# A change to a kernel

A Trainium2 kernel in raw Bass. Each change is traced through the code before it is run; then its result is given, and at the end why.

## The inputs

From the reference program:

~~~python
kernel_name = 'mk_decoder_preln_d2_seqx_r4_0a6ac5'
~~~

The reference program's inputs, by name, type and shape:

~~~text
x: float32 [8, 512, 256]
ctx_1024: float32 [8, 64, 256]
mask_BxSxS2_ff0: float32 [8, 512, 64]
L0_attn_w_attn: float32 [768, 256]
L0_attn_w_proj: float32 [256, 256]
L0_xattn_wq: float32 [256, 256]
L0_xattn_bq: float32 [256]
L0_xattn_wk: float32 [256, 256]
L0_xattn_bk: float32 [256]
L0_xattn_wv: float32 [256, 256]
L0_xattn_bv: float32 [256]
L0_xattn_wo: float32 [256, 256]
L0_xattn_bo: float32 [256]
L0_ffn_w_router: float32 [256]
L0_ffn_W_qkv: float32 [768, 256]
L0_ffn_W_out: float32 [256, 256]
L0_ffn_g1: float32 [256]
L0_ffn_g2: float32 [256]
L0_ffn_W1: float32 [682, 256]
L0_ffn_W2: float32 [682, 256]
L0_ffn_W3: float32 [256, 682]
L1_attn_qkv_w: float32 [768, 256]
L1_attn_proj_w: float32 [256, 256]
L1_attn_proj_b: float32 [256]
L1_attn_q_norm_w: float32 [16]
L1_attn_k_norm_w: float32 [16]
L1_xattn_WQ_w: float32 [256, 256]
L1_xattn_WQ_b: float32 [256]
L1_xattn_WK_w: float32 [256, 256]
L1_xattn_WK_b: float32 [256]
L1_xattn_WV_w: float32 [256, 256]
L1_xattn_WV_b: float32 [256]
L1_xattn_WO_w: float32 [256, 256]
L1_xattn_WO_b: float32 [256]
L1_ffn_w_up: float32 [8, 1024, 256]
L1_ffn_w_down: float32 [8, 256, 1024]
L1_ffn_b_up: float32 [8, 1024]
L1_ffn_b_down: float32 [8, 256]
L1_ffn_w_router: float32 [8, 256]
~~~

## The kernel

This version passes the check below. Parts that the changes do not touch are left out, as marked.

~~~python
from contextlib import ExitStack
import numpy as np
import concourse.bass as bass
from concourse import mybir
F32 = mybir.dt.float32
BF16 = mybir.dt.bfloat16
I32 = mybir.dt.int32
U32 = mybir.dt.uint32
ALU = mybir.AluOpType
ACT = mybir.ActivationFunctionType
AX = mybir.AxisListType.X
P = 128
B, S, D, H = 8, 512, 256, 16
HD = D // H
TT = S // P
KD = D // P
NG, GH = 4, 4
# ... lines 18 to 20 left out
KROWS = ROWS + 3
# ... lines 22 to 24 left out
def wait(eng, sem, value):
    if not isinstance(value, int) or value > 0:
        eng.wait_ge(sem, value)
def hold(eng, sem, value, passed):
    if not isinstance(value, int):
        eng.wait_ge(sem, value)
        eng.sem_inc(passed)
    elif value > 0:
        eng.wait_ge(sem, value)
def make_constants(nc, c):
    made = nc.alloc_semaphore("constants_made")
    with nc.Block() as block:
        @block.gpsimd
        def _(pool):
            pool.memset(c.ident[:], 0.0).then_inc(made, 1)
            pool.memset(c.causal_kq[:], 0.0).then_inc(made, 1)
# ... lines 41 to 49 stand in the diff
                               pattern=[[1, P]], channel_multiplier=-1).then_inc(made, 1)
            pool.affine_select(out=c.causal_qk[:], in_=c.causal_qk[:], compare_op=ALU.is_ge, fill=NEG, base=0,
                               pattern=[[-1, P]], channel_multiplier=1).then_inc(made, 1)
# ... lines 53 to 63 stand in the diff
    made = []
    def sem(what):
        s = nc.alloc_semaphore(f"{name}_{what}")
        made.append(s)
        return s
    with ExitStack() as ctx:
        def sb(what, shape, dt=F32):
            return ctx.enter_context(nc.sbuf_tensor(f"{name}_{what}", shape, dt))
        def ps(what, shape, dt=F32):
            return ctx.enter_context(nc.psum_tensor(f"{name}_{what}", shape, dt))
# ... lines 74 to 77 left out
        mean_var = sb("mean_var", [P, TT, 2])
        var_eps = sb("var_eps", [P, TT])
        rstd = sb("rstd", [P, TT])
        xn = sb("xn", [P, TT, D])
# ... lines 82 to 110 left out
        ready = sem("ready")
        pool_passed, dve_passed, sp_passed = sem("pool_passed"), sem("dve_passed"), sem("sp_passed")
        loaded = sem("loaded")
        x_loaded = [sem(f"x_loaded{b}") for b in range(B)] if x_in is not None else None
        scaled = sem("scaled")
        ln_stats, ln_aggr, ln_eps, ln_rstd, ln_done = (sem(s) for s in ("ln_stats", "ln_aggr", "ln_eps", "ln_rstd", "ln_done"))
        xt_full, xt_copied = sem("xt_full"), sem("xt_copied")
# ... lines 118 to 138 left out
        with nc.Block() as block:
            @block.sync
            def _(sp):
                def load_x(b):
                    sp.dma_start(c.x[:, b], x_in[b].rearrange("(t p) d -> p t d", p=P)).then_inc(x_loaded[b], 16)
# ... lines 144 to 154 left out
                def stack(b, g):
# ... lines 156 to 163 left out
                    rows = slice((g % 2) * 64, (g % 2) * 64 + 64)
                    for stk, item, which in ((q_stack, 2 * half, Q_PART), (k_stack, 2 * half + 1, K_PART)):
                        for r, part in enumerate(which):
                            sp.dma_start(stk[HD * r:HD * r + HD, GH * g:GH * g + GH, :],
                                         scratch[item, rows, part, :].rearrange("(h d) t -> d h t", d=HD)
                                         ).then_inc(stacked[g], 16)
                def place_shift(number, g):
                    hold(sp, shift_c, number, sp_passed)
                    for i in range(3):
                        sp.dma_start(q_stack[SHIFT + i:SHIFT + i + 1, GH * g:GH * g + GH, :],
                                     shift1[:, g % 2, i, :]).then_inc(shift_placed[g], 16)
                for g in range(NG):
# ... lines 176 to 183 stand in the diff
                        hold(sp, score_full, 64 * b + 16 * g + 16, sp_passed)
                        stack(b + 1, g)
# ... lines 186 to 193 stand in the diff
            def _(pool):
                pool.memset(values[:, :, :, HD:], 1.0).then_inc(ready, 1)
                pool.wait_ge(ready, 1)
                pool.memset(k_stack[SHIFT:KROWS], 1.0).then_inc(ready, 1)
                pool.wait_ge(ready, 2)
                if norm:
                    pool.memset(rms_eps[:], 1e-6).then_inc(ready, 1)
                pool.wait_ge(loaded, 16 * (5 if norm else 3))
                if norm:
                    pool.tensor_scalar(gains[:, 0:1], gains[:, 0:1], HD ** -0.5, None, ALU.mult).then_inc(scaled, 1)
                else:
                    pool.tensor_scalar(wqk[:, :, 0:D], wqk[:, :, 0:D], HD ** -0.5, None, ALU.mult).then_inc(scaled, 1)
                def layer_norm(b):
                    hold(pool, ln_aggr, 4 * b + 4, pool_passed)
                    pool.tensor_scalar(var_eps[:], mean_var[:, :, 1], 1e-5, None, ALU.add).then_inc(ln_eps, 1)
                    pool.wait_ge(ln_eps, b + 1)
                    pool.tensor_tensor(rstd[:], var_eps[:], c.minus_half[:, 0:TT], ALU.pow).then_inc(ln_rstd, 1)
                def square(b, i):
# ... lines 212 to 214 left out
                    pool.tensor_tensor(squares[:, i % 2], qk_raw[:, i], qk_raw[:, i], ALU.mult).then_inc(sq_done, 1)
# ... lines 216 to 218 left out
                def cut(b, i):
                    pool.wait_ge(part1_cut, 4 * b + i + 1)
                    pool.tensor_tensor(parts[:, i, 2], rest[:, i], parts[:, i, 1], ALU.subtract).then_inc(part2_cut, 1)
# ... lines 222 to 224 left out
                def shift(b, g):
# ... lines 226 to 229 left out
                    pool.tensor_tensor(shift1[:, g % 2, 2], shift_rest[:, g % 2], shift1[:, g % 2, 1],
                                       ALU.subtract).then_inc(shift_c, 1)
                def normalise(b, g):
                    pool.wait_ge(recip_done, 4 * b + g + 1)
                    wait(pool, e_full, 2 * b)
                    pool.tensor_tensor(o_norm[:, g], o_raw[:, g % 2], r_denom[:, g % 2], ALU.mult).then_inc(o_done, 1)
# ... lines 236 to 267 left out
            def _(act):
                act.preload_act_table_set("natural_log_exp_and_others")
                act.wait_ge(ready, 3 if norm else 2)
                def transposed(b):
                    for k in range(KD):
                        act.wait_ge(xt_full, 2 * b + k + 1)
# ... lines 274 to 364 left out
            def _(dve):
                def statistics(b):
# ... lines 367 to 371 left out
                    for t in range(TT):
# ... lines 373 to 376 left out
                        dve.bn_aggr(mean_var[:, t], stats[:, t]).then_inc(ln_aggr, 1)
                def layer_norm(b):
                    dve.wait_ge(ln_aggr, 4 * b + 4)
                    wait(dve, xt_full, 2 * b)
                    dve.wait_ge(ln_rstd, b + 1)
                    for t in range(TT):
                        dve.tensor_scalar(xn[:, t], xtile(b, t), mean_var[:, t, 0:1], rstd[:, t:t + 1],
                                          ALU.subtract, ALU.mult).then_inc(ln_done, 1)
# ... lines 385 to 432 left out
                def add(b):
                    for t in range(2):
                        dve.wait_ge(e_full, 2 * b + t + 1)
                        dst = c.x[:, b, 2 * t:2 * t + 2] if isinstance(b, int) else c.x[:, bass.ds(b, 1), 2 * t:2 * t + 2, :]
# ... lines 437 to 647 left out
def cross_attention(nc, c, name, w_q, w_k, w_v, w_o, bias_q, bias_k, bias_v, ctx_t, ctx_twice, mask_t=None):
    masked = mask_t is not None
    made = []
    S2 = ctx_t.shape[1] // B
    NP = H // 2
    def sem(what):
        s = nc.alloc_semaphore(f"{name}_{what}")
        made.append(s)
        return s
    with ExitStack() as ctx:
        def sb(what, shape, dt=F32):
            return ctx.enter_context(nc.sbuf_tensor(f"{name}_{what}", shape, dt))
        def ps(what, shape, dt=F32):
            return ctx.enter_context(nc.psum_tensor(f"{name}_{what}", shape, dt))
        wq, wk, wv = (sb(what, [P, KD, D]) for what in ("wq", "wk", "wv"))
        wo = sb("wo", [P, NG, D])
        bias = sb("bias", [P, 4])
# ... lines 665 to 668 left out
        mean_var = sb("mean_var", [P, TT, 2])
        var_eps = sb("var_eps", [P, TT])
        rstd = sb("rstd", [P, TT])
        xn = sb("xn", [P, TT, D])
# ... lines 673 to 696 left out
        ready, scaled = sem("ready"), sem("scaled")
        pool_passed, dve_passed, sp_passed = sem("pool_passed"), sem("dve_passed"), sem("sp_passed")
        loaded, ctx_loaded = sem("loaded"), sem("ctx_loaded")
        ln_stats, ln_aggr, ln_eps, ln_rstd, ln_done = (sem(s) for s in ("ln_stats", "ln_aggr", "ln_eps", "ln_rstd", "ln_done"))
        xt_full, xt_copied, qk_full = sem("xt_full"), sem("xt_copied"), sem("qk_full")
# ... lines 702 to 728 left out
        with nc.Block() as block:
            @block.sync
            def _(sp):
# ... lines 732 to 738 left out
                def load(b):
                    hold(sp, v_full, b, sp_passed)
                    src = ctx_twice[b] if isinstance(b, int) else ctx_twice[bass.ds(b, 1)].rearrange("o k p n -> (o k) p n")
# ... lines 742 to 816 left out
                def normalise(b, g):
                    pool.wait_ge(recip_done, 4 * b + g + 1)
                    wait(pool, e_full, 2 * b)
                    pool.tensor_tensor(o_norm[:, g], o_raw[:, g], r_denom[:, g], ALU.mult).then_inc(o_done, 1)
# ... lines 821 to 1125 left out
def mixture_of_depths(nc, c, w_router, w_qkv, w_o, gain1, gain2, w_1, w_2, w_3):
    made = []
    R = P
    SB = 2
    BS = B // SB
# ... lines 1131 to 1134 left out
    def sem(what):
        s = nc.alloc_semaphore(f"depths_{what}")
        made.append(s)
        return s
    with ExitStack() as ctx:
        def allocate(to):
            return (lambda what, shape, dt=F32: to.enter_context(nc.sbuf_tensor(f"depths_{what}", shape, dt)),
                    lambda what, shape, dt=F32: to.enter_context(nc.psum_tensor(f"depths_{what}", shape, dt)))
        sb, ps = allocate(ctx)
# ... lines 1144 to 1155 left out
        with ExitStack() as inner:
            sb1, ps1 = allocate(inner)
            router = sb1("router", [P, D])
            column = sb1("column", [P, P])
            before = sb1("before", [P, P])
            stats = sb1("stats", [P, TT, 6])
            mean_var = sb1("mean_var", [P, TT, 2])
            var_eps = sb1("var_eps", [P, TT])
            rstd = sb1("rstd", [P, TT])
# ... lines 1165 to 1176 left out
            ready, router_loaded = sem("ready"), sem("router_loaded")
            pool_passed, dve_passed = sem("pool_passed"), sem("dve_passed")
            ln_stats, ln_aggr, ln_eps, ln_rstd, ln_done = (sem(s) for s in ("ln_stats", "ln_aggr", "ln_eps", "ln_rstd", "ln_done"))
# ... lines 1180 to 1194 left out
            with nc.Block() as block:
# ... lines 1196 to 1207 left out
                def _(pool):
# ... lines 1209 to 1212 left out
                    pool.affine_select(out=before[:], in_=before[:], compare_op=ALU.is_gt, fill=0.0, base=0,
                                       pattern=[[-1, P]], channel_multiplier=1).then_inc(ready, 1)
# ... lines 1215 to 1239 left out
                def _(dve):
# ... lines 1241 to 1250 left out
                    def normalise(b, slot):
                        dve.wait_ge(ln_aggr, TT * b + TT)
                        wait(dve, chosen_full, b - 1)
                        wait(dve, h_added, b - 1)
                        dve.wait_ge(ln_rstd, b + 1)
                        for t in range(TT):
                            dve.tensor_scalar(h[:, slot, t], xtile(b, t), mean_var[:, t, 0:1], rstd[:, t:t + 1],
                                              ALU.subtract, ALU.mult).then_inc(ln_done, 1)
                        wait(dve, rows_full, b - 1)
                        wait(dve, counted, COUNTS * (b - 1))
                        wait(dve, scored, TT * b)
                        for t in range(TT):
                            dve.wait_ge(ln_done, TT * b + t + 1)
                            dve.scalar_tensor_tensor(product[:, t], h[:, slot, t], 1.0, router[:], ALU.mult, ALU.mult,
                                                     accum_out=score[:, slot, t:t + 1]).then_inc(scored, 1)
# ... lines 1266 to 1301 left out
                def _(pe):
                    def gather(b, slot):
                        pe.wait_ge(scored, TT * b + TT)
                        wait(pe, counted, COUNTS * (b - 1))
                        for t in range(TT):
                            last = pe.transpose(score_rows[:, slot, P * t:P * t + P], score[:, slot, t:t + 1].to_broadcast([P, P]), c.ident[:])
                        last.then_inc(rows_full, 1)
                        pe.wait_ge(picked, TT * b + TT)
                        wait(pe, back_copied, b - 1)
                        for t in range(TT):
                            last = pe.transpose(back_ps[:, slot, P * t:P * t + P], pick[:, slot, t], c.ident[:])
                        last.then_inc(back_full, 1)
                        wait(pe, sq_done, b - 1)
                        for t in range(TT):
                            last = pe.matmul(chosen_ps[:, slot, 0:D], pick[:, slot, t], h[:, slot, t], start=(t == 0), stop=(t == TT - 1))
                        last.then_inc(chosen_full, 1)
                    pairs(pe, gather)
        xT = sb("xT", [P, KD, S])
        rows = sb("rows", [P, BS, D])
# ... lines 1321 to 1337 left out
        constants, rms_done, rows_done, t_full, qk_full, v_full, v_copied = (
# ... lines 1339 to 1343 left out
        score_full, max_done, exp_done, sums_inverted, probs_scaled, turned, turned_copied = (
# ... lines 1345 to 1363 left out
        with nc.Block() as block:
# ... lines 1365 to 1461 left out
            def _(dve):
# ... lines 1463 to 1487 left out
                def attend(s):
                    for i in range(UNITS + 7):
# ... lines 1490 to 1499 left out
                        if 2 <= i <= UNITS + 1:
                            dve.wait_ge(turned, n - 1)
# ... lines 1502 to 1506 left out
                def feed_forward(s):
                    for f in range(FT):
# ... lines 1509 to 1511 left out
                        dve.tensor_tensor(gated[0:r, f], silu[0:r, f % 2], turned_ps[0:r, f % 2], ALU.mult).then_inc(gated_done, 1)
                    for i in range(BS + 1):
# ... lines 1514 to 1518 left out
                        if i >= 1:
                            q = BS * s + i - 1
                            for half in range(2):
                                dve.wait_ge(back_out, 2 * q + half + 1)
                                b = bank("back", s, 2 * (i - 1) + half)
                                dst = c.x[:, q, 2 * half:2 * half + 2]
                                dve.tensor_tensor(dst, general[:, b].rearrange("p (t d) -> p t d", t=2), dst, ALU.add).then_inc(general_read[b], 1)
# ... lines 1526 to 1539 left out
            def _(pe):
# ... lines 1541 to 1550 left out
                def turn(j):
                    pe.wait_ge(rows_done, BS * j + BS)
# ... lines 1553 to 1588 left out
                def turn_probs(n):
# ... lines 1590 to 1595 left out
                    last.then_inc(turned, 1)
# ... lines 1597 to 1666 left out
                attend(0)
                project(1)
                feed_forward(0)
                attend(1)
# ... lines 1671 to 1698 stand in the diff
        return s
    with ExitStack() as ctx:
        def sb(what, shape, dt=F32):
            return ctx.enter_context(nc.sbuf_tensor(f"experts_{what}", shape, dt))
        def ps(what, shape, dt=F32):
# ... lines 1704 to 1713 stand in the diff
        down_bias = sb("down_bias", [E, D])
        router = sb("router", [P, KD, E])
        stats = sb("stats", [P, NT, 6])
        mean_var = sb("mean_var", [P, NT, 2])
        var_eps = sb("var_eps", [P, NT])
        rstd = sb("rstd", [P, NT])
# ... lines 1720 to 1723 left out
        best, best2, place, place2, gap, odds, total, gate1, gate2 = (
            sb(what, [P, NT]) for what in ("best", "best2", "place", "place2", "gap", "odds", "total", "gate1", "gate2"))
        gates = sb("gates", [P, NT, E])
# ... lines 1727 to 1730 left out
        thresholds = sb("thresholds", [P, E, NT])
        filled_tiles = sb("filled_tiles", [P, E, NT])
        tiles = sb("tiles", [P, E])
        tile0 = sb("tile0", [P, E])
# ... lines 1735 to 1746 stand in the diff
        token_now = sb("token_now", [P, 2], U32)
        result = sb("result", [P, 2, D])
        up_ps = ps("up_ps", [P, 4, S])
        down_ps = ps("down_ps", [P, 2, S])
        turn_ps = ps("turn_ps", [P, 2, S])
        loaded, biases_loaded, weights_loaded = sem("loaded"), sem("biases_loaded"), sem("weights_loaded")
        ready, ln_stats, ln_aggr, ln_eps, ln_rstd, ln_done = (
            sem(s) for s in ("ready", "ln_stats", "ln_aggr", "ln_eps", "ln_rstd", "ln_done"))
# ... lines 1755 to 1761 stand in the diff
            sem(s) for s in ("bias_taken", "up_full", "gelu_done", "down_full", "weighted", "added"))
        sp_passed, dve_passed, pool_passed = sem("sp_passed"), sem("dve_passed"), sem("pool_passed")
        def tile_loop(eng, body):
            body(0, 0)
            body(1, 1)
            body(2, 0)
            with eng.Fori(1, (TILES - 3) // 2) as j:
                body(2 * j + 1, 1)
                body(2 * j + 2, 0)
        def expert_at(eng, i):
            cell = expert_of[0:1, i:i + 1] if isinstance(i, int) else expert_of[0:1, bass.ds(i, 1)]
            return eng.value_load(cell, min_val=0, max_val=E - 1)
# ... lines 1774 to 1780 stand in the diff
                sp.dma_start(router[:], w_router.rearrange("(k p) e -> p k e", p=P)).then_inc(loaded, 16)
                sp.dma_start(up_bias[:], b_up).then_inc(biases_loaded, 16)
# ... lines 1783 to 1807 stand in the diff
                for e in range(E):
                    pool.memset(count[:, :, e], float(e)).then_inc(ready, 1)
                pool.memset(ones[:], 1.0).then_inc(ready, 1)
                pool.memset(earlier[:], 1.0).then_inc(ready, 1)
# ... lines 1812 to 1836 stand in the diff
                    pool.indirect_dma_start(out=out.rearrange("b s d -> (b s) d"),
# ... lines 1838 to 1847 stand in the diff
                for b in range(B):
                    wait(act, logits_full, b - 1)
                    for k in range(KD):
                        act.wait_ge(xt_full, 2 * b + k + 1)
                        act.activation(xnT[:, b % 2, k], up_ps[:, (2 * b + k) % 4], ACT.Copy).then_inc(xt_copied, 1)
                act.wait_ge(logits_full, B)
                act.activation(logits[:].rearrange("p n e -> p (n e)"), down_ps[:, 0, 0:NT * E], ACT.Copy).then_inc(logits_copied, 1)
                act.wait_ge(routed, 12)
                act.activation(odds[:], gap[:], ACT.Exp).then_inc(odds_done, 1)
                for i in range(NT // 4):
                    act.wait_ge(gt_full, i + 1)
                    act.activation(gatesT[:, 4 * i:4 * i + 4].rearrange("e n p -> e (n p)"), up_ps[0:E, i % 4], ACT.Copy).then_inc(gt_copied, 1)
                act.preload_act_table_set("gelu_and_others")
                act.wait_ge(biases_loaded, 32)
                act.wait_ge(stored, 16 * B)
                act.wait_ge(routed, route_steps)
                def units(i, slot):
                    wait(act, gelu_done, UT * (i - 1))
                    act.activation(bias_now[:, slot], of(up_bias, expert_at(act, i)), ACT.Copy).then_inc(bias_taken, 1)
                    act.wait_ge(bias_taken, i + 1)
                    wait(act, down_full, i - 1)
                    for u in range(UT):
                        if u % 4 == 0:
                            act.wait_ge(up_full, 2 * i + u // 4 + 1)
                        act.activation(hidden[:, slot, u], up_ps[:, 2 * slot + u // 4, P * (u % 4):P * (u % 4) + P], ACT.Gelu,
                                       bias=bias_now[:, slot, u:u + 1]).then_inc(gelu_done, 1)
                tile_loop(act, units)
                units(TILES - 2, 1)
                units(TILES - 1, 0)
            @block.vector
            def _(dve):
                for b in range(B):
                    for t in range(TT):
                        dve.bn_stats(stats[:, TT * b + t], c.x[:, b, t]).then_inc(ln_stats, 1)
                for n in range(NT):
                    dve.wait_ge(ln_stats, n + 1)
# ... lines 1884 to 1897 stand in the diff
                def then(instruction):
                    nonlocal steps
                    steps += 1
                    instruction.then_inc(routed, 1)
                    dve.wait_ge(routed, steps)
                def pick(source, value, number, one_hot):
                    then(dve.tensor_reduce(value[:], source[:], AX, ALU.max))
                    then(dve.tensor_tensor(past[:], source[:], wide(value[:]), ALU.is_lt))
# ... lines 1906 to 1912 stand in the diff
                pick(logits, best2, place2, second)
                then(dve.tensor_tensor(gap[:], best2[:], best[:], ALU.subtract))
                assert steps == 12
                then(dve.tensor_tensor(chosen[:], first[:], second[:], ALU.add))
                dve.wait_ge(odds_done, 1)
                then(dve.tensor_scalar(total[:], odds[:], 1.0, None, ALU.add))
                then(dve.reciprocal(gate1[:], total[:]))
                then(dve.tensor_tensor(gate2[:], gate1[:], odds[:], ALU.mult))
                then(dve.tensor_tensor(gates[:], first[:], wide(gate1[:]), ALU.mult))
# ... lines 1922 to 1929 left out
                while span < NT:
                    then(dve.tensor_copy(running[:, 1 - at, 0:span], running[:, at, 0:span]))
                    then(dve.tensor_tensor(running[:, 1 - at, span:], running[:, at, span:], running[:, at, 0:NT - span], ALU.add))
                    at, span = 1 - at, 2 * span
                then(dve.tensor_tensor(position[:, 1:], position[:, 1:], running[:, at, 0:NT - 1], ALU.add))
                then(dve.tensor_tensor(filled_tiles[:], thresholds[:], running[:, at, NT - 1].unsqueeze(2).to_broadcast([P, E, NT]), ALU.is_lt))
                then(dve.tensor_reduce(tiles[:], filled_tiles[:], AX, ALU.add))
                for e in range(1, E):
                    then(dve.tensor_tensor(tile0[:, e:e + 1], tile0[:, e - 1:e], tiles[:, e - 1:e], ALU.add))
                then(dve.scalar_tensor_tensor(position[:], tile0[:].unsqueeze(1).to_broadcast([P, NT, E]), float(P), position[:], ALU.mult, ALU.add))
                for k, one_hot in enumerate((first, second)):
# ... lines 1941 to 1968 stand in the diff
                    dve.tensor_copy(tileT[:, slot], turn_ps[:, slot, 0:D].rearrange("p (k n) -> p k n", k=KD)).then_inc(turned_copied, 1)
                    e = expert_at(dve, i)
                    dve.tensor_copy(up_now[:, slot].rearrange("p k u -> p (k u)"), of(up, e)).then_inc(weights_copied, 1)
                def weigh(i, slot):
                    dve.wait_ge(down_full, i + 1)
                    dve.wait_ge(taken, 2 * i + 2)
                    wait(dve, added, 16 * (i - 1))
# ... lines 1976 to 1985 stand in the diff
                tile_loop(dve, tile)
                take(TILES - 1, 0)
                weigh(TILES - 2, 1)
                weigh(TILES - 1, 0)
            @block.tensor
            def _(pe):
                pe.wait_ge(loaded, 16)
                for b in range(B + 1):
                    if b < B:
                        pe.wait_ge(ln_done, TT * b + TT)
                        for k in range(KD):
# ... lines 1997 to 2000 left out
                            last.then_inc(xt_full, 1)
                    if b >= 1:
# ... lines 2003 to 2008 left out
                        last.then_inc(logits_full, 1)
# ... lines 2010 to 2012 left out
                pe.matmul(turn_ps[:, 0, 0:NT * E], ones[:], marks, start=True, stop=True).then_inc(ranks_full, 1)
                pe.wait_ge(routed, 19)
                for i in range(NT // 4):
                    wait(pe, gt_copied, i - 3)
                    for t in range(4):
                        last = pe.transpose(up_ps[0:E, i % 4, P * t:P * t + P], gates[:, 4 * i + t], c.ident[:])
# ... lines 2019 to 2032 stand in the diff
                    for k in range(KD):
                        last = pe.transpose(turn_ps[:, slot, P * k:P * k + P], tile_rows[:, slot, P * k:P * k + P], c.ident[:])
                    last.then_inc(turned, 1)
                def units(i, slot):
# ... lines 2037 to 2045 left out
                def output(i, slot):
                    e = expert_at(pe, i)
                    pe.wait_ge(gelu_done, UT * i + UT)
                    wait(pe, weighted, i - 1)
# ... lines 2050 to 2056 left out
                def tile(i, slot):
                    units(i + 1, 1 - slot)
                    turn(i + 2, slot)
                    output(i, slot)
# ... lines 2061 to 2064 left out
    nc.clear_and_free_semaphores(made)
    nc.all_engine_barrier()
class Shared:
    def __init__(self, nc, ctx):
        def sb(name, shape, dt=F32):
            return ctx.enter_context(nc.sbuf_tensor(name, shape, dt))
        self.x = sb("x_stream", [P, B, TT, D])
        self.ident = sb("ident", [P, P])
        self.ident_b = sb("ident_b", [P, P], BF16)
        self.causal_kq = sb("causal_kq", [P, P], BF16)
# ... lines 2075 to 2081 stand in the diff
        rows = np.zeros((NG, GH, 32, D), np.float32)
        rows[:, :, :HD] = w.reshape(NG, GH, HD, D)
        if bias is not None:
            rows[0, 0, HD] = bias
        return rows.reshape(NG, P, D)
# ... lines 2087 to 2117 left out
                    i["mask_t"] if masked else None)
STAGES = {
    "1": lambda nc, c, i: self_attention(nc, c, "self0", i["l0_qk"], i["l0_v"], i["l0_o"], True, x_in=i["x"]),
    "2": lambda nc, c, i: cross_stage(nc, c, "x0", i, False),
# ... lines 2122 to 2128 stand in the diff
        c = Shared(nc, ctx)
        constants_made = make_constants(nc, c)
        nc.clear_and_free_semaphores(constants_made)
        nc.all_engine_barrier()
# ... lines 2133 to 2147 left out
~~~

## The check

Each version is built for the chip and then run in the instruction-level simulator with its race detector on. The run must end, and the outputs must be finite and agree with the reference within bounds. A version can fail by a data race, a semaphore race, a deadlock, NaN or inf, wrong values, a read of memory that it has not written, or a refusal by the build. The simulator fills memory that was never written with NaN and refuses most reads of bytes that still belong to an earlier tile.

## Change 1, to the kernel above

~~~diff
--- before.py
+++ after.py
@@ -41,9 +41,7 @@
             pool.memset(c.causal_qk[:], 0.0).then_inc(made, 1)
             pool.memset(c.head_ones[:], 1.0).then_inc(made, 1)
             pool.memset(c.minus_half[:], -0.5).then_inc(made, 1)
-            pool.memset(c.slots.filling[:], 0.0).then_inc(made, 1)
-            pool.wait_ge(made, 6)
-            pool.memset(c.slots.filling[:, Slots.ID:Slots.ID + 1].bitcast(U32), Slots.NOBODY).then_inc(made, 1)
+            pool.wait_ge(made, 5)
             pool.affine_select(out=c.ident[:], in_=c.ident[:], compare_op=ALU.not_equal, fill=1.0, base=0,
                                pattern=[[-1, P]], channel_multiplier=1).then_inc(made, 1)
             pool.affine_select(out=c.causal_kq[:], in_=c.causal_kq[:], compare_op=ALU.is_ge, fill=NEG, base=0,
@@ -53,11 +51,11 @@
             view = c.head_ones[:].rearrange("p (h d) -> p h d", d=HD)
             pool.affine_select(out=view, in_=view, compare_op=ALU.is_ge, fill=0.0, base=0,
                                pattern=[[-HD, P // HD], [0, HD]], channel_multiplier=1).then_inc(made, 1)
-            pool.wait_ge(made, 11)
+            pool.wait_ge(made, 9)
             pool.affine_select(out=view, in_=view, compare_op=ALU.is_ge, fill=0.0, base=HD - 1,
                                pattern=[[HD, P // HD], [0, HD]], channel_multiplier=-1).then_inc(made, 1)
             pool.tensor_copy(c.ident_b[:], c.ident[:]).then_inc(made, 1)
-            pool.wait_ge(made, 13)
+            pool.wait_ge(made, 11)
     return [made]
 def self_attention(nc, c, name, w_qk, w_v, w_o, causal, norm_weights=None, x_in=None):
     norm = norm_weights is not None
@@ -176,8 +174,6 @@
                     stack(0, g)
                 place_shift(1, 0)
                 def sequence(b):
-                    if x_in is not None:
-                        c.slots.fill(sp, b)
                     for g in range(NG):
                         for group in ((1, 2), (), (3,), (4,))[g]:
                             place_shift(4 * b + group + 1, group % NG)
@@ -186,8 +182,6 @@
                 sequence(0)
                 with sp.Fori(1, B - 1) as b:
                     sequence(b)
-                if x_in is not None:
-                    c.slots.fill(sp, B - 1)
                 for g in (1, 2, 3):
                     place_shift(4 * (B - 1) + g + 1, g)
             @block.gpsimd
@@ -1671,28 +1665,15 @@
                 feed_forward(1)
     nc.clear_and_free_semaphores(made)
     nc.all_engine_barrier()
-class Slots:
-    E = 8
-    TILES = 2 * B * S // P + E - 1
-    FILLED = B * -(-TILES // B)
-    ID, GATES = D, D + 1
-    ROW = D + 1 + E
-    NOBODY = 1 << 20
-    def __init__(self, nc, ctx):
-        self.dram = nc.dram_tensor("expert_rows_dram", [self.FILLED, P, self.ROW], F32).ap()
-        self.filling = ctx.enter_context(nc.sbuf_tensor("filling", [P, self.ROW], F32))
-        self.filled = nc.alloc_semaphore("slots_filled")
-    def fill(self, sp, b):
-        n = self.FILLED // B
-        dst = self.dram[n * b:n * b + n] if isinstance(b, int) else self.dram[bass.ds(n * b, n)]
-        sp.dma_start(dst.rearrange("n p d -> p n d"), self.filling[:].unsqueeze(1).to_broadcast([P, n, self.ROW])).then_inc(self.filled, 16)
-def mixture_of_experts(nc, c, slots, w_router, w_up, b_up, w_down, b_down, out):
+def mixture_of_experts(nc, c, w_router, w_up, b_up, w_down, b_down, out):
     made = []
     E = w_up.shape[0]
     U = w_up.shape[2]
     UT = U // P
     NT = B * TT
-    TILES, ROW, ID, GATES = slots.TILES, slots.ROW, slots.ID, slots.GATES
+    TILES = 2 * B * S // P + E - 1
+    TABLE = TILES + 1
+    NOBODY = float(1 << 20)
     def sem(what):
         s = nc.alloc_semaphore(f"moe_{what}")
         made.append(s)
@@ -1704,10 +1685,10 @@
             return ctx.enter_context(nc.psum_tensor(f"experts_{what}", shape, dt))
         up = sb("up", [P, E, KD * U])
         down = sb("down", [P, E, UT * D])
-        ROUTING = 4
+        ROUTING = 6
         xn = down[:, 7].rearrange("p (s t d) -> p s t d", s=2, d=D)
         xnT = down[:, 6].rearrange("p (s k n) -> p s k n", s=2, n=S)
-        gatesT = down[0:E, 4:6].rearrange("e o (n p) -> e (o n) p", p=P)
+        gatesT = down[0:E, 6:8].rearrange("e o (n p) -> e (o n) p", p=P)
         up_now = c.x[:, 0:4].rearrange("p (s b) t d -> p s (b t d)", s=2).rearrange("p s (k u) -> p s k u", k=KD)
         hidden = c.x[:, 4:6].rearrange("p s t d -> p s (t d)").rearrange("p s (u n) -> p s u n", n=P)
         up_bias = sb("up_bias", [P, E, UT])
@@ -1735,12 +1716,22 @@
         position = sb("position", [P, NT, E])
         where = sb("where", [P, 2, NT])
         slot_of = sb("slot_of", [P, 2, NT], U32)
-        tile_number = sb("tile_number", [P, TILES])
-        expert = sb("expert", [P, 2, TILES])
-        expert_of = sb("expert_of", [P, TILES], U32)
-        numbers = sb("numbers", [P, NT], U32)
-        rows = sb("rows", [P, 2, TT, ROW])
-        tile_rows = sb("tile_rows", [P, 2, ROW])
+        slot_tile, slot_row = sb("slot_tile", [P, 2, NT], U32), sb("slot_row", [P, 2, NT], U32)
+        tile_of, row_of = sb("tile_of", [P, 2, NT]), sb("row_of", [P, 2, NT])
+        tile_number = sb("tile_number", [P, TABLE])
+        row_number = sb("row_number", [P, P])
+        expert = sb("expert", [P, 2, TABLE])
+        expert_of = sb("expert_of", [P, TABLE], U32)
+        numbers = sb("numbers", [P, NT])
+        row_hot = sb("row_hot", [P, 4, P])
+        tile_hot = sb("tile_hot", [P, 4, 2, TABLE])
+        table = sb("table", [P, 2, TABLE])
+        vacant = sb("vacant", [P, TABLE])
+        source, target = sb("source", [P, TABLE]), sb("target", [P, TABLE])
+        source_row, target_row = sb("source_row", [P, TABLE], U32), sb("target_row", [P, TABLE], U32)
+        rows = nc.dram_tensor("expert_rows_dram", [B * S, D], F32).ap()
+        tile_rows = sb("tile_rows", [P, 2, D])
+        source_now = sb("source_now", [P, 2], U32)
         tileT = sb("tileT", [P, 2, KD, P])
         bias_now = sb("bias_now", [P, 2, UT])
         gate_now = sb("gate_now", [P, 2])
@@ -1755,7 +1746,8 @@
         xt_full, xt_copied, logits_full, logits_copied = (sem(s) for s in ("xt_full", "xt_copied", "logits_full", "logits_copied"))
         routed, odds_done, ranks_full, gt_full, gt_copied = (sem(s) for s in ("routed", "odds_done", "ranks_full", "gt_full", "gt_copied"))
         bias_full, bias_added = sem("bias_full"), sem("bias_added")
-        rows_done, scattered, stored = sem("rows_done"), [sem(f"scattered{i}") for i in range(2)], sem("stored")
+        rows_stored, stored = [sem(f"rows_stored{i}") for i in range(2)], sem("stored")
+        hot, table_full, located = sem("hot"), sem("table_full"), sem("located")
         rows_in = [sem(f"rows_in{i}") for i in range(2)]
         turned, turned_copied, weights_copied, taken = (sem(s) for s in ("turned", "turned_copied", "weights_copied", "taken"))
         bias_taken, up_full, gelu_done, down_full, weighted, added = (
@@ -1774,7 +1766,7 @@
         def of(tensor, e):
             return tensor[:, bass.ds(e, 1)].rearrange("p o n -> p (o n)")
         assert TILES % 2 == 1
-        route_steps = 55
+        route_steps = 59
         with nc.Block() as block:
             @block.sync
             def _(sp):
@@ -1783,25 +1775,16 @@
                 sp.dma_start(down_bias[:], b_down).then_inc(biases_loaded, 16)
                 for e in range(E):
                     sp.dma_start(up[:, e].rearrange("p (k u) -> p k u", k=KD), w_up[e].rearrange("(k p) u -> p k u", p=P)).then_inc(weights_loaded, 16)
+                for b in range(B):
+                    sp.wait_ge(ln_done, TT * b + TT)
+                    sp.dma_start(rows[S * b:S * b + S].rearrange("(t p) d -> p t d", p=P), xn[:, b % 2]).then_inc(rows_stored[b % 2], 16)
                 for e in range(E):
                     if e == ROUTING:
                         sp.wait_ge(bias_full, NT // 2)
-                        sp.wait_ge(gt_copied, NT // 4)
-                        sp.wait_ge(logits_full, 1)
                     sp.dma_start(down[:, e].rearrange("p (u d) -> p u d", d=D), w_down[e].rearrange("(u p) d -> p u d", p=P)).then_inc(weights_loaded, 16)
                 for b in range(B):
                     sp.wait_ge(bias_added, 2 * b + 2)
                     sp.dma_start(out[b].rearrange("(t p) d -> p t d", p=P), c.x[:, b]).then_inc(stored, 16)
-                sp.wait_ge(scattered[0], 16 * NT)
-                sp.wait_ge(scattered[1], 16 * NT)
-                def fetch(i, slot):
-                    hold(sp, turned, i - 1, sp_passed)
-                    hold(sp, taken, 2 * (i - 1), sp_passed)
-                    src = slots.dram[i] if isinstance(i, int) else slots.dram[bass.ds(i, 1)].rearrange("o p d -> (o p) d")
-                    sp.dma_start(tile_rows[:, slot], src).then_inc(rows_in[slot], 16)
-                tile_loop(sp, fetch)
-                fetch(TILES - 2, 1)
-                fetch(TILES - 1, 0)
                 sp.wait_ge(stored, 16 * B)
             @block.gpsimd
             def _(pool):
@@ -1812,25 +1795,24 @@
                 pool.memset(tile0[:], 0.0).then_inc(ready, 1)
                 pool.memset(expert[:], 0.0).then_inc(ready, 1)
                 pool.iota(thresholds[:], pattern=[[0, E], [P, NT]], base=0, channel_multiplier=0, allow_small_or_imprecise_dtypes=True).then_inc(ready, 1)
-                pool.iota(tile_number[:], pattern=[[1, TILES]], base=0, channel_multiplier=0, allow_small_or_imprecise_dtypes=True).then_inc(ready, 1)
-                pool.iota(numbers[:], pattern=[[P, NT]], base=0, channel_multiplier=1).then_inc(ready, 1)
-                pool.wait_ge(ready, E + 7)
+                pool.iota(tile_number[:], pattern=[[1, TABLE]], base=0, channel_multiplier=0, allow_small_or_imprecise_dtypes=True).then_inc(ready, 1)
+                pool.iota(numbers[:], pattern=[[P, NT]], base=1, channel_multiplier=1, allow_small_or_imprecise_dtypes=True).then_inc(ready, 1)
+                pool.iota(row_number[:], pattern=[[1, P]], base=0, channel_multiplier=0, allow_small_or_imprecise_dtypes=True).then_inc(ready, 1)
+                pool.wait_ge(ready, E + 8)
                 pool.affine_select(out=earlier[:], in_=earlier[:], compare_op=ALU.is_gt, fill=0.0, base=0,
                                    pattern=[[1, P]], channel_multiplier=-1).then_inc(ready, 1)
                 pool.wait_ge(ln_aggr, NT)
                 pool.tensor_scalar(var_eps[:], mean_var[:, :, 1], 1e-5, None, ALU.add).then_inc(ln_eps, 1)
                 pool.wait_ge(ln_eps, 1)
                 pool.tensor_tensor(rstd[:], var_eps[:], c.minus_half[:, 0:NT], ALU.pow).then_inc(ln_rstd, 1)
-                pool.wait_ge(slots.filled, 16 * B)
-                for b in range(B):
-                    pool.wait_ge(rows_done, (TT + 2) * (b + 1))
-                    for t in range(TT):
-                        for k in range(2):
-                            pool.indirect_dma_start(
-                                out=slots.dram.rearrange("n p d -> (n p) d"),
-                                out_offset=bass.IndirectOffsetOnAxis(ap=slot_of[:, k, TT * b + t:TT * b + t + 1], axis=0),
-                                in_=rows[:, b % 2, t], in_offset=None).then_inc(scattered[b % 2], 16)
-                pool.wait_ge(stored, 16 * B)
+                for i in range(2):
+                    pool.wait_ge(rows_stored[i], 16 * B // 2)
+                def gather(i, slot):
+                    hold(pool, located, i + 1, pool_passed)
+                    hold(pool, turned, i - 1, pool_passed)
+                    pool.indirect_dma_start(out=tile_rows[:, slot], out_offset=None, in_=rows,
+                                            in_offset=bass.IndirectOffsetOnAxis(ap=source_now[:, slot:slot + 1], axis=0)
+                                            ).then_inc(rows_in[slot], 16)
                 def accumulate(i, slot):
                     hold(pool, weighted, i + 1, pool_passed)
                     hold(pool, added, 16 * i, pool_passed)
@@ -1838,10 +1820,17 @@
                                             out_offset=bass.IndirectOffsetOnAxis(ap=token_now[:, slot:slot + 1], axis=0),
                                             in_=result[:, slot], in_offset=None, bounds_check=B * S - 1, oob_is_err=False,
                                             compute_op=ALU.add).then_inc(added, 16)
-                tile_loop(pool, accumulate)
+                for i in range(3):
+                    gather(i, i % 2)
+                pool.wait_ge(stored, 16 * B)
+                def tile(i, slot):
+                    gather(i + 3, 1 - slot)
+                    accumulate(i, slot)
+                tile_loop(pool, tile)
                 accumulate(TILES - 2, 1)
                 accumulate(TILES - 1, 0)
                 pool.wait_ge(added, 16 * TILES)
+                pool.wait_ge(rows_in[TILES % 2], 16 * ((TILES + 2) // 2))
             @block.scalar
             def _(act):
                 act.preload_act_table_set("natural_log_exp_and_others")
@@ -1884,14 +1873,13 @@
                     dve.bn_aggr(mean_var[:, n], stats[:, n]).then_inc(ln_aggr, 1)
                 dve.wait_ge(ln_rstd, 1)
                 dve.wait_ge(ln_aggr, NT)
-                def normalise(to, b, done):
+                for b in range(B):
+                    wait(dve, xt_full, 2 * (b - 1))
+                    wait(dve, rows_stored[b % 2], 16 * (b // 2))
                     for t in range(TT):
                         n = TT * b + t
-                        dve.tensor_scalar(to[:, b % 2, t, 0:D], c.x[:, b, t], mean_var[:, n, 0:1], rstd[:, n:n + 1],
-                                          ALU.subtract, ALU.mult).then_inc(done, 1)
-                for b in range(B):
-                    wait(dve, xt_full, 2 * (b - 1))
-                    normalise(xn, b, ln_done)
+                        dve.tensor_scalar(xn[:, b % 2, t], c.x[:, b, t], mean_var[:, n, 0:1], rstd[:, n:n + 1],
+                                          ALU.subtract, ALU.mult).then_inc(ln_done, 1)
                 def wide(a):
                     return a.unsqueeze(2).to_broadcast([P, NT, E])
                 steps = 0
@@ -1906,7 +1894,7 @@
                     then(dve.scalar_tensor_tensor(past[:], past[:], float(E), count[:], ALU.mult, ALU.add))
                     then(dve.tensor_reduce(number[:], past[:], AX, ALU.min))
                     then(dve.tensor_tensor(one_hot[:], count[:], wide(number[:]), ALU.is_equal))
-                dve.wait_ge(ready, E + 8)
+                dve.wait_ge(ready, E + 9)
                 dve.wait_ge(logits_copied, 1)
                 pick(logits, best, place, first)
                 then(dve.scalar_tensor_tensor(logits[:], first[:], NEG, logits[:], ALU.mult, ALU.add))
@@ -1941,28 +1929,44 @@
                     then(dve.tensor_tensor(one_hot[:], one_hot[:], position[:], ALU.mult))
                     then(dve.tensor_reduce(where[:, k], one_hot[:], AX, ALU.add))
                 then(dve.tensor_copy(slot_of[:], where[:]))
-                for b in range(B):
-                    wait(dve, scattered[b % 2], 16 * 2 * TT * (b // 2))
-                    normalise(rows, b, rows_done)
-                    dve.tensor_copy(rows[:, b % 2, :, ID:ID + 1].bitcast(U32).rearrange("p t o -> p (t o)"), numbers[:, TT * b:TT * b + TT]).then_inc(rows_done, 1)
-                    dve.tensor_copy(rows[:, b % 2, :, GATES:], gates[:, TT * b:TT * b + TT]).then_inc(rows_done, 1)
-                    if b == 0:
-                        for e in range(1, E):
-                            then(dve.scalar_tensor_tensor(expert[:, e % 2], tile_number[:], tile0[:, e:e + 1], expert[:, (e - 1) % 2], ALU.is_ge, ALU.add))
-                        then(dve.tensor_copy(expert_of[:], expert[:, (E - 1) % 2]))
-                        assert steps == route_steps, steps
-                    for i in (2 * b, 2 * b + 1):
-                        dve.wait_ge(bias_full, i + 1)
-                        dve.wait_ge(rows_done, (TT + 2) * (b + 1))
-                        dst = c.x[:, b, 2 * (i % 2):2 * (i % 2) + 2]
-                        dve.tensor_tensor(dst, up_ps[:, i % 4].rearrange("p (t d) -> p t d", t=2), dst, ALU.add).then_inc(bias_added, 1)
+                then(dve.tensor_scalar(slot_tile[:], slot_of[:], 7, None, ALU.logical_shift_right))
+                then(dve.tensor_scalar(slot_row[:], slot_of[:], P - 1, None, ALU.bitwise_and))
+                then(dve.tensor_copy(tile_of[:], slot_tile[:]))
+                then(dve.tensor_copy(row_of[:], slot_row[:]))
+                for e in range(1, E):
+                    then(dve.scalar_tensor_tensor(expert[:, e % 2], tile_number[:], tile0[:, e:e + 1], expert[:, (e - 1) % 2], ALU.is_ge, ALU.add))
+                then(dve.tensor_copy(expert_of[:], expert[:, (E - 1) % 2]))
+                assert steps == route_steps, steps
+                def bias(i):
+                    dve.wait_ge(bias_full, i + 1)
+                    dst = c.x[:, i // 2, 2 * (i % 2):2 * (i % 2) + 2]
+                    dve.tensor_tensor(dst, up_ps[:, i % 4].rearrange("p (t d) -> p t d", t=2), dst, ALU.add).then_inc(bias_added, 1)
+                for m in range(2 * NT):
+                    n, k = m // 2, m % 2
+                    wait(dve, table_full, m - 3)
+                    dve.tensor_scalar(row_hot[:, m % 4], row_number[:], row_of[:, k, n:n + 1], None, ALU.is_equal).then_inc(hot, 1)
+                    for v, value in enumerate((numbers, (gate1, gate2)[k])):
+                        dve.tensor_scalar(tile_hot[:, m % 4, v], tile_number[:], tile_of[:, k, n:n + 1], value[:, n:n + 1],
+                                          ALU.is_equal, ALU.mult).then_inc(hot, 1)
+                    if m % 4 == 3:
+                        bias(m // 4)
+                dve.wait_ge(table_full, 2 * NT)
+                then(dve.tensor_copy(table[:].rearrange("p v n -> p (v n)"), turn_ps[:, 1, 0:2 * TABLE]))
+                then(dve.tensor_scalar(source[:], table[:, 0], -1.0, 0.0, ALU.add, ALU.max))
+                then(dve.tensor_scalar(vacant[:], table[:, 0], 0.0, NOBODY, ALU.is_equal, ALU.mult))
+                then(dve.scalar_tensor_tensor(target[:], table[:, 0], -1.0, vacant[:], ALU.add, ALU.add))
+                then(dve.tensor_copy(source_row[:], source[:]))
+                then(dve.tensor_copy(target_row[:], target[:]))
+                def locate(i, slot):
+                    hold(dve, rows_in[slot], 8 * (i - slot), dve_passed)
+                    cell = source_row[:, i:i + 1] if isinstance(i, int) else source_row[:, bass.ds(i, 1)]
+                    dve.tensor_copy(source_now[:, slot:slot + 1], cell).then_inc(located, 1)
                 def take(i, slot):
-                    e = expert_at(dve, i)
-                    dve.wait_ge(rows_in[slot], 8 * (i - slot) + 16)
-                    wait(dve, weighted, i - 1)
-                    wait(dve, added, 16 * (i - 1))
-                    dve.tensor_copy(token_now[:, slot:slot + 1], tile_rows[:, slot, ID:ID + 1].bitcast(U32)).then_inc(taken, 1)
-                    dve.tensor_copy(gate_now[:, slot:slot + 1], tile_rows[:, slot, bass.ds(e + GATES, 1)]).then_inc(taken, 1)
+                    hold(dve, weighted, i - 1, dve_passed)
+                    hold(dve, added, 16 * (i - 1), dve_passed)
+                    column = slice(i, i + 1) if isinstance(i, int) else bass.ds(i, 1)
+                    dve.tensor_copy(token_now[:, slot:slot + 1], target_row[:, column]).then_inc(taken, 1)
+                    dve.tensor_copy(gate_now[:, slot:slot + 1], table[:, 1, column]).then_inc(taken, 1)
                 def prepare(i, slot):
                     dve.wait_ge(turned, i + 1)
                     wait(dve, up_full, 2 * (i - 1))
@@ -1976,10 +1980,14 @@
                     dve.tensor_scalar(result[:, slot], down_ps[:, slot, 0:D], gate_now[:, slot:slot + 1], None, ALU.mult).then_inc(weighted, 1)
                 dve.wait_ge(stored, 16 * B)
                 dve.wait_ge(weights_loaded, 16 * 2 * E)
+                locate(0, 0)
+                locate(1, 1)
                 take(0, 0)
                 prepare(0, 0)
                 prepare(1, 1)
+                locate(2, 0)
                 def tile(i, slot):
+                    locate(i + 3, 1 - slot)
                     take(i + 1, 1 - slot)
                     prepare(i + 2, slot)
                     weigh(i, slot)
@@ -2019,14 +2027,20 @@
                     last.then_inc(gt_full, 1)
                 pe.wait_ge(gt_copied, NT // 4)
                 pe.wait_ge(biases_loaded, 32)
-                for i in range(NT // 2):
-                    wait(pe, bias_added, i - 3)
-                    for t in range(2):
-                        last = pe.matmul(up_ps[:, i % 4, D * t:D * t + D], gatesT[:, 2 * i + t], down_bias[:], start=True, stop=True)
-                    last.then_inc(bias_full, 1)
+                for m in range(2 * NT):
+                    pe.wait_ge(hot, 3 * m + 3)
+                    pe.matmul(turn_ps[:, 1, 0:2 * TABLE], row_hot[:, m % 4], tile_hot[:, m % 4].rearrange("p v n -> p (v n)"),
+                              start=(m == 0), stop=(m == 2 * NT - 1)).then_inc(table_full, 1)
+                    if m % 4 == 0:
+                        i = m // 4
+                        wait(pe, bias_added, i - 3)
+                        for t in range(2):
+                            last = pe.matmul(up_ps[:, i % 4, D * t:D * t + D], gatesT[:, 2 * i + t], down_bias[:], start=True, stop=True)
+                        last.then_inc(bias_full, 1)
                 pe.wait_ge(bias_added, NT // 2)
                 pe.wait_ge(routed, route_steps)
                 pe.wait_ge(weights_loaded, 16 * 2 * E)
+                pe.wait_ge(located, 1)
                 def turn(i, slot):
                     pe.wait_ge(rows_in[slot], 8 * (i - slot) + 16)
                     wait(pe, turned_copied, i - 1)
@@ -2075,7 +2089,6 @@
         self.causal_qk = sb("causal_qk", [P, P], BF16)
         self.head_ones = sb("head_ones", [P, P])
         self.minus_half = sb("minus_half", [P, 32])
-        self.slots = Slots(nc, ctx)
 def lay_out(**a):
     a = {k: np.asarray(v) for k, v in a.items()}
     def out_rows(w, bias=None):
@@ -2122,7 +2135,7 @@
     "3": lambda nc, c, i: mixture_of_depths(nc, c, *(i["mod_" + w] for w in ("router", "qkv", "o", "g1", "g2", "w1", "w2", "w3"))),
     "4": lambda nc, c, i: self_attention(nc, c, "self1", i["l1_qk"], i["l1_v"], i["l1_o"], False, norm_weights=(i["l1_qg"], i["l1_kg"])),
     "5": lambda nc, c, i: cross_stage(nc, c, "x1", i, True),
-    "6": lambda nc, c, i: mixture_of_experts(nc, c, c.slots, i["moe_router"], i["moe_up"], i["moe_bu"], i["moe_down"], i["moe_bd"], i["out"]),
+    "6": lambda nc, c, i: mixture_of_experts(nc, c, i["moe_router"], i["moe_up"], i["moe_bu"], i["moe_down"], i["moe_bd"], i["out"]),
 }
 def program(nc, i):
     with ExitStack() as ctx:
~~~

### Trace

1. Hunks in order.
- Constants: the two `filling` memsets go; the `made` waits become 5, 9, 11.
- self_attention: the `c.slots.fill` calls go.
- `Slots` goes; `TILES`, `TABLE` and `NOBODY` become locals.
- `ROUTING` 4 to 6; `gatesT` moves from `down[0:E, 4:6]` to `down[0:E, 6:8]`.
- New SBUF tables; `rows` becomes DRAM; `tile_rows` narrows to D.
- New semaphores `rows_stored[2]`, `hot`, `table_full`, `located`; `route_steps` 59.
- SP: stores `xn[:, b % 2]` to `rows`, drops two waits before the late `down` loads, drops `fetch`.
- Pool: the scatter becomes `gather`, with a new tile body.
- DVE: `xn` waits on `rows_stored`; one-hot tables, `locate`, a new `take`.
- PE: table matmuls into `turn_ps[:, 1]`, mixed with the bias matmuls; `wait_ge(located, 1)`.
- `self.slots` and the stage-6 argument go.

2. Constants. Initial memsets: ident, causal_kq, causal_qk, head_ones, minus_half, five in all. Then ident, kq, qk and one view select give 9; the second view select and the copy give 11. The counts agree, and `ident_b` is copied after ident's select has been counted in 9.

3. Sizes. TILES = 2·8·512/128 + 7 = 71, TABLE = 72, NT = 32. `xn` needs 2·4·256 = 2048 elements and fills `down[:, 7]`, so UT·D = 2048. Removed SBUF per partition: filling 1060, rows 8480, tile_rows 2120, and small tables. Added: row_hot 2048, tile_hot 2304, tile_rows 2048, and small ones near 4.8 KB. Space shrinks. The table output is 144 fp32, within one 2 KiB bank.

4. The moved `gatesT`. It holds 32·128 = 4096 elements, two experts' worth. Tiles 0..15 lie in `down[0:8, 6]`, where `xnT` is; tiles 16..31 lie in `down[0:8, 7]`, where `xn` is. Within expert 7, tiles 16..23 cover `xn` slot 0 and tiles 24..31 cover slot 1, on partitions 0 to 7.

5. Is `xnT` finished when ACT overwrites it? PE reads it for the logits, and ACT passes `act.wait_ge(logits_full, B)` before any gatesT copy. That half is closed by this wait.

6. Is `xn` finished? It has two readers. PE transposes it (`xt_full`), which ACT has seen through 2·B. The new reader is `sp.dma_start(rows[...], xn[:, b % 2]).then_inc(rows_stored[b % 2], 16)`. Every wait on `rows_stored` must be in the diff, because the name is new and the omitted lines are unchanged. There are two:
- DVE: `wait(dve, rows_stored[b % 2], 16 * (b // 2))`. At b = 0, 1 it is no wait; b = 2 waits for 16 on slot 0 (store 0); b = 6 waits for 48 (stores 0, 2, 4); b = 7 waits for 48 (stores 1, 3, 5). Stores 6 and 7 are never awaited by DVE.
- Pool: `pool.wait_ge(rows_stored[i], 16 * B // 2)`, 64 each, covering stores 6 and 7.

7. Does Pool's wait reach ACT before the gatesT write? ACT writes tiles 16..31 at i = 4..7 after `act.wait_ge(gt_full, i + 1)`. PE raises gt_full after `pe.wait_ge(routed, 19)` and `gt_copied`. DVE raises `routed` from its own steps, needing `ready`, `logits_copied`, `odds_done` and a rank count, whose unseen lines cannot name rows_stored. Pool's contributions to that chain, `ready`, `ln_eps` and `ln_rstd`, precede its rows_stored wait. Afterwards Pool raises only rows_in and added, both of which come later than the routing.

8. Could SP close it? SP only issues store 7 after `sp.wait_ge(ln_done, 32)`. Its later signals, `weights_loaded` from the down loads and `stored`, are not awaited by ACT before gatesT. ACT's `wait_ge(biases_loaded, 32)` stands after the copies and counts DMAs issued earlier than the stores. Nothing orders the read by store 6 with ACT's writes at i = 4, 5, nor that by store 7 with i = 6, 7. Even the issue of store 7 is not ordered with them: SP may still be behind when PE and DVE go on.

9. Second pair on the same bytes: the load into `down[:, 7]` on SP, after `sp.wait_ge(bias_full, NT // 2)`. It writes what stores 6 and 7 read. Same queue is no cover: the Trainium skill, DMA: Bandwidth & Descriptors, says that DMAs on one queue are pipelined, that nothing orders DMAs across the 16 engines, and that the completion semaphore is the ordering an author has. bias_full comes from PE after `gt_copied` and `hot`, neither carrying rows_stored. Expert 6's load writes xnT and gatesT bytes, which logits and bias_full cover.

10. Are the two in-flight stores mixed on one semaphore? Store b+2 needs ln_done for b+2, which DVE reaches only after rows_stored of b. One store per semaphore is in flight, so those counts are sound.

11. Table phase. DVE writes slot m % 4 after `table_full` ≥ m−3; PE takes `hot` ≥ 3m+3. At m = 4 DVE waits for 1, and at m = 63 for 60. Bias: PE at m = 4i raises bias_full to i+1, DVE takes it at m = 4i+3, and PE at i = 4 needs bias_added ≥ 1, raised at m = 3. No cycle. Only m = 0 starts the group in that bank, and bias matmuls use up_ps, so the accumulation is not cleared midway.

12. Step count. The four new steps after slot_of make 59 against 55, and the seven expert steps and one copy remain. Later `then` calls pass 59 harmlessly, since the waits are thresholds.

13. Pipeline. gather(i) needs located ≥ i+1 and turned ≥ i−1; locate(i) needs rows_in[slot] ≥ 8(i−slot): i = 2 gives 16, i = 3 gives 16, i = 4 gives 32, each meaning gather i−2 is complete. Start: locate 0, 1; gathers 0, 1; turns; prepare 0, 1; locate 2; gather 2 with turned ≥ 1. Middle, i = 5: gather(8) needs turned ≥ 7, from turn(6), which PE does in tile 4. Last, i = 68: gather(71) reads column 71, inside TABLE. Slot 1 receives gathers 1, 3, ..., 71, which is 36, and the end wait is 16·36. No deadlock.

14. First use of `turn_ps[:, 1]` by the transposes: `pe.wait_ge(located, 1)` follows the table copy, whose step DVE awaited. Closed.

15. Forecast. The routing tables and pipeline counts hold. The fault is reuse of `down[0:8, 7]` by gatesT while stores 6 and 7 may still read `xn`, with no wait between; the load of expert 7 repeats it. The missing order exists on every schedule, so a race detector should report it before any wrong value appears. The expected result is a data race.

Verdict before the run: it fails with a data race (chance of passing: 8 in 100).

### Result

The version failed with a data race.

~~~text
RaceCondition: Single-core race (core 0)
WRITE(experts_down) without proper synchronization with prior op READ(experts_down) that updates moe_rows_stored0 to 64, but this WRITE only waited on moe_rows_stored0 >= 48 since its last clear or decrement (72 increments before that are not counted). The prior op is SDMA packets on HWDGE queue of SP (qSPDynamicHW) engines 0,1,2,3,4,5,6,7,8,9,10,11,12,13,14,15 (#1474 on engine 0).
Prior Instruction I-16033 :  SP DMACopy wait:S[moe_ln_done]>=28 out=[dt.float32@expert_rows_dram_set+786432:[[256, 128], [32768, 4], [1, 256]]] in=[dt.float32@experts_down_set+14336:[[16384, 128], [256, 4], [1, 256]]] queue=qSPDynamicHW mode=Copy oob_is_err=True cce_op=AluOpType.bypass single_packet=False ant_dge_precooked=True  update:S[moe_rows_stored0]+=16
Current Instruction I-16250 : ACT Activation wait:S[moe_gt_full]>=5 out=[dt.float32@experts_down_set+14336:[[16384, 8], [1, 512]]] in=[dt.float32@experts_up_ps_set:[[2048, 8], [1, 512]], 0, 1, 0] func=ActivationFunctionType.Copy  update:S[moe_gt_copied]++1
~~~

## Trying a fix

Steps 6 to 8 found this: I-16033 is store 6 of `xn` slot 0, I-16250 is ACT's `gatesT` copy at i = 4, and 48 is DVE's b = 6 wait. ACT needs 64 on both `rows_stored` semaphores; the expert 7 load of step 9 then follows through `gt_copied` and `bias_full`.

~~~diff
--- before.py
+++ after.py
@@ -1844,4 +1844,6 @@
                 act.wait_ge(routed, 12)
                 act.activation(odds[:], gap[:], ACT.Exp).then_inc(odds_done, 1)
+                for i in range(2):
+                    act.wait_ge(rows_stored[i], 16 * B // 2)
                 for i in range(NT // 4):
                     act.wait_ge(gt_full, i + 1)
~~~

Each semaphore gets four stores of 16, so 64 means every read of `xn` has finished before ACT writes `gatesT`. Stores 6 and 7 need only `ln_done`, raised before routing, so the waits close no cycle. Counts and SBUF space stay as they are. SP's expert 7 load follows through PE. What remains is a later fault in the table or the gather loop that this race hid; the counts there were recounted and hold. Chance of passing: 85 in 100.

The patched version passed the check.

The run confirms the wait: the race is gone, and nothing later fails under the checker; the patched version was not run on a chip. It cures the fault and keeps the change. It gives up the overlap of the copies i = 0 to 3, which write `down[:, 6]`, with the last stores. "every read of `xn` has finished" is too wide for 64: that counts the stores' reads, while PE's rest on `xt_full`.

## Why change 1 failed

The rule is that a compute engine may rewrite bytes that DMAs read only when its write is ordered after the completion of each of those DMAs; a wait for their full completion counts, its own or one reached through another engine, gives that order. It comes from the message and the Trainium skill's DMA page, by which the completion semaphore is the ordering available. Before the change no store read `xn`, and `gatesT` lay in `down[0:E, 4:6]`. A chip could store overwritten rows; this is not run there.

The trace in hindsight. Steps 6 to 8 decided it: listing every wait on `rows_stored` left 48 as the most ACT could know for slot 0, and step 8 named the reported pair.

Steps 7 and 9 have false details. Step 7: "Afterwards Pool raises only rows_in and added"; `hold` also increments `pool_passed` in the loop, which is likewise too late to order the copies. Step 9's "neither carrying rows_stored" is too wide: both carry DVE's waits, up to 48, but nothing for stores 6 and 7. Its "Same queue is no cover" is too wide as well, and step 15 repeats the claim: within one ring, that is one queue of one DMA engine, a later packet's write comes after an earlier packet's read. Of the two DMAs of step 9, both on SP's queue, only accesses whose packets go to different engines lack that order.

The second pair in step 9, expert 7's load against stores 6 and 7, is not in the message. No printed wait orders it in the failing version, but both DMAs are on SP's queue, so it is open only where the store's read and the load's write of the same bytes run on different engines, and no run shows that they do. The patched version orders the pair through ACT in any case. Step 7 partly rested on left-out rank lines, soundly, since `rows_stored` is a new name. The pass under the checker supports steps 10 to 14.

To carry over. When a change gives a buffer a new DMA reader and also moves an alias onto its bytes, check that the alias's write is ordered after the full completion count of the last DMA on each slot it covers, since a double-buffer loop's own waits leave the final store of each slot uncovered.
